# A change to a kernel

A Trainium2 kernel in Tile for eight cores. Each change is traced through the code before it is run; then its result is given, and at the end why.

## The inputs

From the reference program:

~~~python
kernel_name = 'mk_sandwich_d1_jaxref_r4_9863d5'
~~~

The reference program's inputs, by name, type and shape, before any split over the cores:

~~~text
L0_attn_hidden_states: bfloat16 [2, 2048, 1024]
L0_attn_w_qkv: bfloat16 [1536, 1024]
L0_attn_b_qkv: bfloat16 [1536]
L0_attn_w_dense: bfloat16 [1024, 1024]
L0_attn_b_dense: bfloat16 [1024]
L0_ffn_W_base: bfloat16 [1024, 1024]
L0_ffn_b_base: bfloat16 [1024]
L0_ffn_W_router: bfloat16 [8, 1024]
L0_ffn_A: bfloat16 [8, 16, 1024]
L0_ffn_B: bfloat16 [8, 1024, 16]
~~~

## The kernel

This version passes the check below. Parts that the changes do not touch are left out, as marked.

~~~python
import functools
import itertools
import numpy as np
import ml_dtypes
from concourse import mybir
import concourse.bass as bass
from concourse.masks import make_identity
ACT = mybir.ActivationFunctionType
ALU = mybir.AluOpType
F32 = mybir.dt.float32
BF = mybir.dt.bfloat16
ALL8 = ("core_a", "core_b", "hbm")
EPS = 1e-5
SM_SCALE = 1.0 / 32.0
PACE = 0.55
WARM = 0.16
SAFE_LO, SAFE_HI = 1e-25, 1e25
def input_shard_spec():
    return {
        "L0_attn_hidden_states": ("core_a", None, None),
        "L0_attn_w_qkv": (None, ALL8),
        "L0_attn_w_dense": (None, ("core_a", "core_b")),
        "L0_ffn_W_base": (None, ALL8),
        "L0_ffn_W_router": (None, ALL8),
        "L0_ffn_A": (None, None, ALL8),
        "L0_ffn_B": (None, ALL8, None),
    }
def _rope_table():
    inv = (1.0 / 1000000.0 ** (np.arange(0, 32, 2, dtype=np.float32) / 32)).astype(np.float32)
    d = np.arange(128) % 32
    tab = np.zeros((4, 128, 2, 512), np.float32)
    for c in range(4):
        tok = ((4 * np.arange(8)[:, None] + c) * 64 + np.arange(64)[None, :]).reshape(-1).astype(np.float32)
        ang = (tok[None, :] * inv[d % 16][:, None]).astype(np.float32)
        tab[c, :, 0] = np.cos(ang)
        tab[c, :, 1] = np.where(d < 16, -1.0, 1.0)[:, None] * np.sin(ang)
    return tab.reshape(4, 128, 2, 4, 128).transpose(0, 1, 3, 2, 4).astype(ml_dtypes.bfloat16)
def _consts():
    t = np.zeros((128, 320), np.float32)
    for k in range(128):
        t[k, k] = 1.0
        t[k, 128 + (k ^ 16)] = 1.0
        t[k, 256 + k % 64 + 1 : 320] = -1e30
    return t.astype(ml_dtypes.bfloat16)
def _select():
    t = np.zeros((16, 8, 128), np.float32)
    for g in range(8):
        t[g, g] = 1.0
        t[8 + g, g] = 1.0
    return t.astype(ml_dtypes.bfloat16)
def kernel(tc, ins, outs):
# ... lines 52 to 57 left out
    out = outs[0]
    G = [list(range(8))]
    pid_sp = nc.sync.partition_id()
    pid_dv = nc.vector.partition_id()
    rope_dram = nc.inline_tensor(_rope_table(), name="rope_tab")
    const_dram = nc.inline_tensor(_consts(), name="const_tab")
    sel_dram = nc.inline_tensor(_select(), name="sel_tab")
    c_sp = nc.sync.snap(pid_sp % 4)
    c_dv = nc.vector.snap(pid_dv % 4)
    b4_sp = nc.sync.snap(pid_sp // 4 * 4)
    b4_dv = nc.vector.snap(pid_dv // 4 * 4)
    VG = nc.dram_tensor("vgather", [8, 9, 64, 264], BF)
    OL = [nc.dram_tensor("olast%d" % n, [8, 128, 512], BF) for n in range(2)]
    OB = [nc.dram_tensor("ogather%d" % t, [8, 128, 1024], BF) for t in range(4)]
    with (
        tc.tile_pool(name="const", bufs=1) as cst,
        tc.tile_pool(name="wts", bufs=1) as wts,
        tc.tile_pool(name="work", bufs=2) as wk,
        tc.tile_pool(name="pp", bufs=4) as ppool,
        tc.tile_pool(name="small", bufs=3) as sm,
        tc.tile_pool(name="psS", bufs=2, space=bass.MemoryType.PSUM) as psS,
        tc.tile_pool(name="psV", bufs=2, space=bass.MemoryType.PSUM) as psV,
        tc.tile_pool(name="psO", bufs=1, space=bass.MemoryType.PSUM) as psO,
    ):
        WKV = wts.tile([128, 8, 512], BF, name="WKV")
        WQ = wts.tile([128, 8, 1024], BF, name="WQ")
        WD = wts.tile([128, 8, 1024], BF, name="WD")
        WF = wts.tile([128, 8, 1288], BF, name="WF")
        KG = wts.tile([128, 72, 2, 64], BF, name="KG")
        KGv = KG[:].rearrange("p (r b) h k -> p r b (h k)", r=8)
        FL = wts.tile([128, 8, 16], BF, name="FL")
        shared = [WKV[:], WQ[:], WD[:], WF[:], KG[:], FL[:], VG[:]] + [o[:] for o in OB + OL]
        with tc.collective(replica_groups=G, shared_outs=shared, sems=22) as cc:
            sems = list(cc.sems)
            def bcast(dst, src, pattern, acq):
                s = sems.pop(0)
                inc = cc.remote_dma_broadcast_einops(dst, src, remote_sem=s, repeat=pattern)
                cc.wait_inc(s, inc, acquire=[acq])
            warm_in = cst.tile([1, 8], F32, name="warm_in")
            ctab = cst.tile([128, 320], BF, name="ctab")
            ident, perm, cmask = ctab[:, 0:128], ctab[:, 128:256], ctab[:, 256:320]
            w_nat = wts.tile([96, 16, 128], BF, name="w_nat")
            wv = w_qkv[:, :].rearrange("(k e p) f -> p e k f", k=8, e=2)
            wnv = w_nat[:].rearrange("p (k e) f -> p e k f", e=2)
            nc.scalar.dma_start(out=wnv[:, 1], in_=wv[:, 1])
            nc.scalar.dma_start(out=ctab[:], in_=const_dram[:, :])
            nc.vector.memset(warm_in[:], 0.0)
            nc.scalar.activation(out=warm_in[:], in_=warm_in[:], func=ACT.Exp)
            xt = wts.tile([128, 4, 1024], BF, name="xt")
            xv = x_in[0].rearrange("(t jj c i) f -> c jj i t f", c=4, i=64, jj=2)
            def load_x(lo, hi):
                for jj in range(2):
                    nc.sync.dma_start(
                        out=xt[jj * 64 : jj * 64 + 64, lo:hi, :],
                        in_=xv[bass.ds(c_sp, 1), jj, :, lo:hi].rearrange("c i t f -> (c i) t f"),
                    )
            zero = cst.tile([64, 264], BF, name="zero")
            nc.gpsimd.memset(zero[:], 0.0)
            load_x(0, 1)
            nc.sync.dma_start(out=wnv[:, 0], in_=wv[:, 0])
            nc.sync.dma_start(out=VG[:, 0, :, :].rearrange("r p f -> p r f"), in_=zero[:].unsqueeze(1).broadcast_to([64, 8, 264]))
            brow = cst.tile([12, 128], BF, name="brow")
            bview = b_qkv[:].rearrange("(h k s d) -> h s k d", h=2, k=4, s=6, d=32)
            for h in range(2):
                nc.sync.dma_start(out=brow[h * 6 : h * 6 + 6, :].rearrange("o (k d) -> o k d", k=4), in_=bview[h])
            bv = cst.tile([1, 256], BF, name="bv")
# ... lines 124 to 127 left out
            ones1 = cst.tile([1, 128], BF, name="ones1")
            nc.gpsimd.memset(ones1[:], 1.0)
            onesb = cst.tile([128, 128], BF, name="onesb")
            nc.gpsimd.memset(onesb[:], 1.0)
            euler = cst.tile([128, 1], F32, name="euler")
            nc.gpsimd.memset(euler[:], float(np.e))
            mhalf = cst.tile([128, 1], F32, name="mhalf")
            nc.gpsimd.memset(mhalf[:], -0.5)
            iota8 = cst.tile([128, 8], F32, name="iota8")
            for e in range(8):
                nc.gpsimd.memset(iota8[:, e : e + 1], float(e))
            nc.gpsimd.memset(KGv[:, :, 0, :], 0.0)
            pend, clock, last_tag = [], [0], [None]
            def banks(*tags):
                turn = itertools.cycle(tags)
                def get(dt_, n):
                    tag = next(turn)
                    while any(p[2] == tag for p in pend):
                        pend.pop(0)[1]()
                    last_tag[0] = tag
                    t_ = (psV if tag == "acc" else psO).tile([128, 512], F32, tag=tag, name="p_" + tag)
                    return t_[:].bitcast(dt_)[:, :n] if dt_ != F32 else t_[:, :n]
                get.skip = lambda: next(turn)
                return get
            bank_a, bank_b, bank_all = banks("oA"), banks("oB"), banks("oA", "oB", "acc", "acc")
            def stage(n):
                return wk.tile([128, 1288], BF, tag="stage", name="stage", bufs=3)[:, :n]
            order = tc.manual_schedule()
            order.__enter__()
            def warm(n):
                ps = psS.tile([128, 1024], F32, tag="S", name="warm")
                for _ in range(n):
                    nc.tensor.matmul(ps[:, 0:320], lhsT=ident, rhs=ctab[:], start=True, stop=True)
            ptw = [None, None]
            for e in (1, 0):
                ptw[e] = psS.tile([128, 1024], F32, tag="S", name="ptw")[:].bitcast(BF)[:, 0:1024]
                for n in range(8):
                    nc.tensor.transpose(ptw[e][:, n * 96 : n * 96 + 96], w_nat[:, 2 * n + e, :], ident[0:96, 0:96])
            ev, od = (p[:, 0:768].rearrange("p (k s d) -> p s k d", k=8, s=3) for p in ptw)
            mkv = stage(512)
            nc.scalar.copy(out=mkv[:, 0:256].rearrange("p (k d) -> p k d", k=8), in_=od[:, 1])
            nc.vector.tensor_copy(out=mkv[:, 256:512].rearrange("p (k d) -> p k d", k=8), in_=od[:, 2])
            bcast(WKV[:], mkv, "R p c -> S p R c", WKV[:])
            mq = stage(1024)
            mqv = mq.rearrange("p (h b k d) -> p h b k d", h=2, b=4, k=4)
            for h in range(2):
                for s in range(4):
                    srcq = (ev[:, s] if s < 3 else od[:, 0]).rearrange("p (h k) d -> p h k d", h=2)
                    nc.scalar.copy(out=mqv[:, h, (s % 2) * 2 + s // 2], in_=srcq[:, h])
                wq = WQ[:, :, h * 512 : h * 512 + 512]
                bcast(wq, mq[:, h * 512 : h * 512 + 512], "R p c -> S p R c", wq)
            rope = cst.tile([128, 4, 2, 128], BF, name="rope")
            def load_rope(lo, hi):
                nc.sync.dma_start(
                    out=rope[:, lo:hi], in_=rope_dram[bass.ds(c_sp, 1), :, lo:hi].rearrange("c p t s i -> (c p) t s i")
                )
            def behind(src_, *dsts):
                for dst in dsts:
                    nc.vector.tensor_scalar(out=dst, in0=src_, scalar1=0.0, scalar2=None, op0=ALU.mult)
            behind(mkv[0:1, 0:1], rope[0:1, 0, 0, 0:1], xt[0:1, 1, 0:1], xt[64:65, 1, 0:1])
            load_rope(0, 2)
            load_x(1, 2)
            biasT = cst.tile([128, 10], F32, name="biasT")
# ... lines 191 to 199 left out
            def rstd_of(mv):
                r = sm.tile([128, 1], F32, tag="rstd", name="rstd")
                ve = sm.tile([128, 1], F32, tag="ve", name="ve")
                nc.vector.tensor_scalar(out=ve[:], in0=mv[:, 1:2], scalar1=EPS, scalar2=None, op0=ALU.add)
                nc.gpsimd.tensor_tensor(out=r[:], in0=ve[:], in1=mhalf[:], op=ALU.pow)
                return r
            def stats():
                return sm.tile([128, 2, 6], F32, tag="st", name="st")
            def moments(st):
                mv = sm.tile([128, 2], F32, tag="mv", name="mv")
                nc.vector.bn_aggr(out=mv[:], in_=st[:].rearrange("p a b -> p (a b)"))
                return mv[:, 0:1], rstd_of(mv)
            def scaled(dst, src, mr):
                nc.vector.tensor_scalar(
                    out=dst, in0=src, scalar1=mr[0], scalar2=mr[1][:], op0=ALU.subtract, op1=ALU.mult
                )
            def half(n):
                return slice(n * 512, n * 512 + 512)
            def transposed(dst, src, pt, act=False):
                for n in range(2):
                    for k in range(4 * n, 4 * n + 4):
                        nc.tensor.transpose(pt[:, k * 128 : k * 128 + 128], src[:, k * 128 : k * 128 + 128], ident)
                    if act:
                        d = dst[:, 4 * n : 4 * n + 4].rearrange("p k c -> p (k c)")
                        if n == 0:
                            nc.scalar.copy(out=d, in_=pt[:, half(n)])
                        else:
                            nc.vector.tensor_copy(out=d, in_=pt[:, half(n)])
                if not act:
                    nc.vector.tensor_copy(out=dst.rearrange("p k c -> p (k c)"), in_=pt)
            class Rope:
                def __init__(self, dst3, ps, bias_cols, nblk, t, act):
                    self.dst3, self.ps, self.nblk, self.t = dst3, ps, nblk, t
                    self.qb = wk.tile([128, 512], BF, tag="qb", name="qb")[:, : 128 * nblk]
                    if act:
                        for b in range(nblk):
# ... lines 236 to 238 left out
                            )
                    else:
                        nc.vector.tensor_tensor(
                            out=self.blocks(self.qb),
# ... lines 243 to 246 left out
                def blocks(self, a):
                    return a.rearrange("p (b t) -> p b t", b=self.nblk)
                def turn(self):
                    nblk = self.nblk
                    nc.tensor.matmul(self.ps, lhsT=perm, rhs=self.qb, start=True, stop=True)
                    t1 = wk.tile([128, 512], BF, tag="t1", name="t1")[:, : 128 * nblk]
                    t2 = wk.tile([128, 512], BF, tag="t2", name="t2")[:, : 128 * nblk]
                    cos = rope[:, self.t, 0].unsqueeze(1).broadcast_to([128, nblk, 128])
                    sin = rope[:, self.t, 1].unsqueeze(1).broadcast_to([128, nblk, 128])
                    nc.vector.tensor_tensor(out=self.blocks(t1), in0=self.blocks(self.qb), in1=cos, op=ALU.mult)
                    nc.vector.tensor_tensor(out=self.blocks(t2), in0=self.blocks(self.ps), in1=sin, op=ALU.mult)
                    four = lambda a: a.rearrange("p (b j q) -> p b j q", b=nblk, j=2)
                    nc.vector.tensor_tensor(out=self.dst3, in0=four(t1), in1=four(t2), op=ALU.add)
            VGf = VG[:, :, :, :].rearrange("r b p f -> (r b) p f")
            src_dv, src_sp = [], []
            for r in range(4):
# ... lines 263 to 271 left out
            KX = wts.tile([128, 2, 2, 64], BF, name="KX")
            VX56 = wts.tile([128, 264], BF, name="VX56")
            VX7 = wts.tile([128, 264], BF, name="VX7")
            def later(f):
                pend.append((clock[0] + 2, f, last_tag[0]))
            def settle(every=False):
                while pend and (every or pend[0][0] <= clock[0]):
                    pend.pop(0)[1]()
            def norm_stats(t):
                st = stats()
                for n in range(2):
                    nc.vector.bn_stats(out=st[:, n, :], in_=xt[:, t, half(n)])
                return moments(st)
            def norm_scale(t, mr):
                xn = wk.tile([128, 1024], BF, tag="xn", name="xn")
                scaled(xn[:], xt[:, t, :], mr)
                return xn
            def norm_turn(t, xn, ps, act=False):
                xT = wts.tile([128, 8, 128], BF, name="xnT%d" % t)
                transposed(xT[:], xn[:], ps(BF, 1024), act)
                xnT[t] = xT
            def piece(t, ps, act=False):
# ... lines 294 to 305 left out
                kown = wk.tile([128, 2, 2, 64], BF, tag="kown", name="kown")
# ... lines 307 to 324 left out
                vown = wk.tile([128, 8, 33], BF, tag="vown", name="vown")
# ... lines 326 to 332 left out
                def rest():
                    if not act:
                        turn.turn()
                        ksend()
                    bcast(vdst, vown[:].rearrange("p k d -> p (k d)"), "R p f -> S R p f", vdst)
                    sent.add(t)
# ... lines 339 to 343 left out
            def gather(t):
                kd = wts.tile([128, 2, 2, 4, 64], BF, name="Kd%d" % t)
                vd = wts.tile([128, 2, 2, 264], BF, name="Vd%d" % t)
# ... lines 347 to 366 left out
            bd_b = cst.tile([128, 1024], BF, name="bd_b")
            bb_b = cst.tile([128, 1024], BF, name="bb_b")
            nat = {}
            def load_tail():
                wd_nat = nat["wd_nat"] = wts.tile([128, 8, 2, 64], BF, name="wd_nat")
# ... lines 372 to 377 left out
                wb_nat = nat["wb_nat"] = wts.tile([128, 8, 128], BF, name="wb_nat")
                nc.sync.dma_start(out=wb_nat[:], in_=W_base[:, :].rearrange("(n p) d -> p n d", p=128))
                a_nat = nat["a_nat"] = wts.tile([128, 128], BF, name="a_nat")
                nc.sync.dma_start(out=a_nat[:], in_=A_in[:, :, :].rearrange("e r d -> (e r) d"))
                r_nat = nat["r_nat"] = wts.tile([8, 128], BF, name="r_nat")
                nc.sync.dma_start(out=r_nat[:], in_=W_router[:, :])
                bb_nat = nat["bb_nat"] = wts.tile([128, 8, 16], BF, name="bb_nat")
                nc.sync.dma_start(out=bb_nat[:], in_=B_in[:, :, :].rearrange("e o r -> o e r"))
                nc.sync.dma_start(out=bd_b[:], in_=b_dense[:].rearrange("(o f) -> o f", o=1).broadcast_to([128, 1024]))
                nc.sync.dma_start(out=bb_b[:], in_=b_base[:].rearrange("(o f) -> o f", o=1).broadcast_to([128, 1024]))
            def tail_weights(ps):
                yield ("gap", 4)
                wd_nat, wb_nat, a_nat, r_nat, bb_nat = (nat[k] for k in ("wd_nat", "wb_nat", "a_nat", "r_nat", "bb_nat"))
                md = stage(1024)
                pt = ps(BF, 1024)
                for n in range(8):
                    nc.tensor.transpose(
                        pt[:, n * 128 : n * 128 + 128], wd_nat[:, n].rearrange("p k d -> p (k d)"), ident
                    )
                nc.vector.tensor_copy(out=md, in_=pt)
                yield 0.5
                bcast(WD[:], md, "R p f -> S p R f", WD[:])
                yield ("gap", 1)
                mf = stage(1288)
                pt = ps(BF, 1024)
                for n in range(8):
                    nc.tensor.transpose(pt[:, n * 128 : n * 128 + 128], wb_nat[:, n], ident)
                nc.vector.tensor_copy(out=mf[:, 0:1024], in_=pt)
                yield 0.5
                yield ("gap", 1)
                pt = ps(BF, 1024)
                nc.tensor.transpose(pt[:, 0:128], a_nat[:], ident)
                nc.tensor.transpose(pt[:, 128:136], r_nat[:], ident[0:8, 0:8])
                nc.tensor.transpose(pt[:, 136:264], bb_nat[:].rearrange("p e r -> p (e r)"), ident)
                nc.vector.tensor_copy(out=mf[:, 1024:1288], in_=pt[:, 0:264])
                yield 0.2
                bcast(WF[:], mf, "R p f -> S p R f", WF[:])
                yield ("gap", 6)
                sent.add("weights")
            QT = [wts.tile([128, 2, 2, 4, 64], BF, name="QT%d" % t) for t in range(4)]
            def project_half(t, h, ps, act=False):
                bank = ps(F32, 512)
                for blk in range(4):
                    c0 = (h * 4 + blk) * 128
                    for k in range(8):
                        nc.tensor.matmul(
                            bank[:, blk * 128 : blk * 128 + 128],
                            lhsT=WQ[:, k, c0 : c0 + 128],
                            rhs=xnT[t][:, k, :],
                            start=(k == 0),
# ... lines 428 to 430 left out
                turn = Rope(QT[t][:, :, h].rearrange("p j b q -> p b j q"), bank, biasT[:, 4 * h : 4 * h + 4], 4, t, act)
                later(lambda: (turn.turn(), turned.add((t, h))))
            PX = [wts.tile([128, 1024], BF, name="PX%d" % u) for u in range(2)]
            REC = wts.tile([128, 16, 8], F32, name="REC")
            ctxT = {}
            def attention(slots, maxima=None):
                todo = []
                step = 0
                def flush(upto):
                    while todo and todo[0][0] <= upto:
                        todo.pop(0)[1]()
                for j in slots:
                    t, jj = j // 2, j % 2
                    if jj == 0:
                        ctxT[t] = wk.tile([128, 8, 128], BF, tag="ctxT", name="ctxT", bufs=4)
                    yield ("slot", j)
                    mrow = maxima(j) if maxima is not None else None
                    for u in range(2):
                        tiles = [(j, 0), (j, 1)] + [(i, a) for i in range(max(0, j - 3), j) for a in range(2)]
                        if j == 5 or j == 7:
                            tiles.append("x")
                        if j == 6:
                            tiles.append("x6")
                        grp = Group(j, u, len(tiles))
                        diag = None
                        for n, tl in enumerate(tiles):
                            if tl == "x6" and mrow is None:
                                part = (PX[u][64:128], VX56[64:128])
                            else:
                                part = scores(j, u, tl, mrow)
                                step += 1
                            last = n == len(tiles) - 1
                            if n == 0:
                                diag = part
                            else:
                                todo.append((step + 2, functools.partial(grp.weigh, *part)))
                            if last:
                                todo.append((step + 2, functools.partial(grp.weigh, *diag)))
                                todo.append((step + 2, grp.normalise))
                                todo.append((step + 4, grp.transpose))
                            flush(step)
                            yield None
                flush(step + 9)
            def scores(j, u, tl, mrow):
                t, jj = j // 2, j % 2
                q = QT[t]
                S = psS.tile([128, 1024], F32, tag="S", name="S")
                krows = slice(0, 128)
                if mrow is None and spent[0] < WARM:
                    n = int((WARM - spent[0]) * 1950)
                    nc.tensor.matmul(S[:, 0:n], lhsT=ident, rhs=WKV[:, 0, 0:n], start=True, stop=True)
                spent[0] = 0.0
                if mrow is not None and tl == "x" and j == 5:
                    krows = slice(0, 64)
                elif tl == "x6":
                    krows = slice(64, 128)
                last = mrow is None
                for h in range(2):
                    for bk in range(2):
                        r = 2 * u + bk
                        rows = slice(32 * r, 32 * r + 32)
                        o = S[:, bk * 512 + h * 256 : bk * 512 + h * 256 + 256]
                        rhs = q[rows, jj, h].rearrange("p b q -> p (b q)")
                        if tl == "x" and j == 5 or tl == "x6":
                            mine = slice(64, 128) if tl == "x6" else slice(0, 64)
                            nc.tensor.matmul(o[mine], lhsT=KX[rows, h, 0, :], rhs=rhs, start=True, stop=last)
                            if mrow is None:
                                rhs6 = QT[3][rows, 0, h].rearrange("p b q -> p (b q)")
                                nc.tensor.matmul(o[64:128], lhsT=KX[rows, h, 0, :], rhs=rhs6, start=True, stop=True)
                        elif tl == "x":
                            nc.tensor.matmul(
                                o, lhsT=KX[rows, h].rearrange("p n k -> p (n k)"), rhs=rhs, start=True, stop=last
                            )
                        else:
                            i, a = tl
                            lk = Kd[i][rows, h, 2 * a : 2 * a + 2, :].rearrange("p r k -> p (r k)")
                            nc.tensor.matmul(o, lhsT=lk, rhs=rhs, start=True, stop=last)
                        if mrow is not None:
                            for p in range(2):
                                g = bk * 4 + h * 2 + p
                                nc.tensor.matmul(
                                    S[krows, g * 128 : g * 128 + 128],
                                    lhsT=SEL[0][:, g, krows],
                                    rhs=mrow[u][:],
                                    start=False,
                                    stop=True,
                                    skip_group_check=True,
                                )
                if mrow is not None:
                    nc.vector.tensor_scalar(
                        out=S[krows, :], in0=S[krows, :], scalar1=2000.0, scalar2=None, op0=ALU.min
                    )
                if tl == "x" and j == 5 and mrow is None:
                    P = PX[u]
                elif tl == (j, 0):
                    P = ppool.tile([128, 1024], BF, tag="Pd", name="Pd", bufs=2)
                else:
                    P = ppool.tile([128, 1024], BF, tag="P", name="P")
                nc.scalar.activation(out=P[krows, :], in_=S[krows, :], func=ACT.Exp, scale=SM_SCALE)
                if tl == (j, 0):
                    nc.gpsimd.affine_select(
                        out=P[0:64, :],
                        in_=P[0:64, :],
                        pattern=[[0, 16], [1, 64]],
                        compare_op=ALU.is_ge,
                        fill=0.0,
                        base=0,
                        channel_multiplier=-1,
                    )
                if tl == "x" and j == 5:
                    return P[0:64], VX56[0:64]
                if tl == "x6":
                    return P[64:128], VX56[64:128]
                if tl == "x":
                    return P[:], VX7[:]
                return P[:], Vd[tl[0]][:, tl[1], :]
            class Group:
                def __init__(self, j, u, count):
                    self.j, self.u, self.count, self.n = j, u, count, 0
                    self.bank = None
                def weigh(self, P, V):
                    if self.bank is None:
                        self.bank = psV.tile([128, 512], F32, tag="acc", name="acc")
# ... lines 554 to 568 left out
                def normalise(self):
                    rec = REC[:, 2 * self.j + self.u, :].unsqueeze(2)
                    nc.vector.reciprocal(out=rec, in_=self.acc[:, :, 32:33])
                    self.cn = wk.tile([128, 8, 32], BF, tag="cn", name="cn")
                    nc.vector.tensor_tensor(
                        out=self.cn[:], in0=self.acc[:, :, 0:32], in1=rec.broadcast_to([128, 8, 32]), op=ALU.mult
                    )
                def transpose(self):
                    t, jj = self.j // 2, self.j % 2
                    pt = self.bank[:, 264:392].bitcast(BF)
                    cf = self.cn[:].rearrange("p g d -> p (g d)")
                    for h in range(2):
                        nc.tensor.transpose(pt[:, h * 128 : h * 128 + 128], cf[:, h * 128 : h * 128 + 128], ident)
                    dst = ctxT[t][:].rearrange("p (h u e) t -> p u h e t", h=2, u=2)[:, self.u]
                    nc.vector.tensor_copy(
                        out=dst[:, :, :, jj * 64 : jj * 64 + 64], in_=pt.rearrange("p (h e q) -> p h e q", h=2, e=2)
                    )
                    done.add((self.j, self.u))
            done, SEL, spent = set(), [None], [0.0]
            def row_maxima(j):
                t, jj = j // 2, j % 2
                out_ = []
                for u in range(2):
                    mneg = sm.tile([128, 8], F32, tag="mneg", name="mneg")
                    for bk in range(2):
                        rows = slice(32 * (2 * u + bk), 32 * (2 * u + bk) + 32)
                        for h in range(2):
                            for p in range(2):
                                g = bk * 4 + h * 2 + p
                                lq = QT[t][rows, jj, h, 2 * p : 2 * p + 2, :].rearrange("p e q -> p (e q)")
                                S = psS.tile([128, 1024], F32, tag="S", name="S")
# ... lines 600 to 609 left out
                                m2 = sm.tile([128, 2], F32, tag="m2", name="m2")
# ... lines 611 to 624 left out
                    mhl = sm.tile([128, 16], BF, tag="mhl", name="mhl")
# ... lines 626 to 629 left out
                    mT = sm.tile([16, 128], BF, tag="mT", name="mT")
# ... lines 631 to 633 left out
            def route(hp):
                lg = sm.tile([128, 136], F32, tag="lg", name="lg", bufs=2)
                nc.vector.tensor_copy(out=lg[:], in_=hp)
                mx = sm.tile([128, 8], F32, tag="mx", name="mx")
                ix = sm.tile([128, 8], mybir.dt.uint32, tag="ix", name="ix")
                nc.vector.max_with_indices(mx[:], ix[:], lg[:, 128:136])
                df = sm.tile([128, 1], F32, tag="df", name="df")
                nc.vector.tensor_tensor(out=df[:], in0=mx[:, 1:2], in1=mx[:, 0:1], op=ALU.subtract)
                ee = sm.tile([128, 1], F32, tag="ee", name="ee")
                nc.gpsimd.tensor_tensor(out=ee[:], in0=euler[:], in1=df[:], op=ALU.pow)
                ixf = sm.tile([128, 2], F32, tag="ixf", name="ixf")
                nc.vector.tensor_copy(out=ixf[:], in_=ix[:, 0:2])
                yield ("gap", 2)
                ep = sm.tile([128, 1], F32, tag="ep", name="ep")
                nc.vector.tensor_scalar(out=ep[:], in0=ee[:], scalar1=1.0, scalar2=0.5, op0=ALU.add, op1=ALU.mult)
                ww = sm.tile([128, 2], F32, tag="ww", name="ww")
                nc.vector.reciprocal(out=ww[:, 0:1], in_=ep[:])
                nc.vector.tensor_tensor(out=ww[:, 1:2], in0=ww[:, 0:1], in1=ee[:], op=ALU.mult)
                g1 = sm.tile([128, 8], F32, tag="g1", name="g1")
                g2 = sm.tile([128, 8], F32, tag="g2", name="g2")
# ... lines 654 to 659 left out
                hw = sm.tile([128, 128], BF, tag="hw", name="hw", bufs=2)
# ... lines 661 to 667 left out
            def post(t, fin, ps_):
                y = wk.tile([128, 1024], BF, tag="y", name="y")
# ... lines 670 to 681 left out
                yn = wk.tile([128, 1024], BF, tag="yn", name="yn")
                scaled(yn[:], y[:], mr)
                x1 = wk.tile([128, 1024], BF, tag="x1", name="x1")
# ... lines 685 to 691 left out
                xn = wk.tile([128, 1024], BF, tag="xn", name="xn")
                scaled(xn[:], x1[:], mr)
                yield ("gap", 2)
                xT = wk.tile([128, 8, 128], BF, tag="x1T", name="x1T")
# ... lines 696 to 704 left out
                y2 = wk.tile([128, 1024], BF, tag="y", name="y")
                st = stats()
                for n in range(2):
# ... lines 708 to 714 left out
                    if n == 0:
# ... lines 716 to 718 left out
                        hwT = sm.tile([128, 128], BF, tag="hwT", name="hwT", bufs=2)
                        nc.vector.tensor_copy(out=hwT[:], in_=pt)
                        ps_.skip()
                        yield ("hold", 2)
                    nc.tensor.matmul(ps, lhsT=hwT[:], rhs=WF[:, 4 * n : 4 * n + 4, 1160:1288], start=False, stop=True)
                    nc.vector.tensor_tensor(out=y2[:, half(n)], in0=ps, in1=bb_b[:, half(n)], op=ALU.add)
                    nc.vector.bn_stats(out=st[:, n, :], in_=y2[:, half(n)])
                    yield 0.27
                yield ("gap", 1)
                mr = moments(st)
                yield ("gap", 2)
                yn = wk.tile([128, 1024], BF, tag="yn", name="yn")
                scaled(yn[:], y2[:], mr)
                fin.append(wk.tile([128, 1024], BF, tag="fin", name="fin"))
                nc.vector.tensor_tensor(out=fin[0][:], in0=yn[:], in1=x1[:], op=ALU.add)
            def post_last(t, fin, between):
                ps_all = banks("acc", "acc")
                def shift_of(mr):
                    b = sm.tile([128, 1], F32, tag="shift", name="shift")
                    nc.vector.tensor_scalar(
                        out=b[:], in0=mr[0], scalar1=mr[1][:], scalar2=-1.0, op0=ALU.mult, op1=ALU.mult
                    )
                    return b
                S = psS.tile([128, 1024], F32, tag="S", name="S")
                st = stats()
                for n in range(2):
                    for k in range(8):
                        nc.tensor.matmul(S[:, half(n)], lhsT=ctxT[t][:, k, :], rhs=WD[:, k, half(n)], start=(k == 0), stop=False)
                    nc.tensor.matmul(S[:, half(n)], lhsT=ones1[:], rhs=bd_b[0:1, half(n)], start=False, stop=True)
                    nc.vector.bn_stats(out=st[:, n, :], in_=S[:, half(n)])
                    yield 1.9
                warm(14)
                mr = moments(st)
                z = wk.tile([128, 1024], BF, tag="y", name="y")
                st = stats()
                for n in range(2):
                    nc.vector.scalar_tensor_tensor(
                        out=z[:, half(n)], in0=S[:, half(n)], scalar=mr[1][:], in1=xt[:, t, half(n)], op0=ALU.mult, op1=ALU.add
                    )
                    nc.vector.bn_stats(out=st[:, n, :], in_=z[:, half(n)])
                b1 = shift_of(mr)
                mr = moments(st)
                warm(14)
                yield 1.9
                xn = wk.tile([128, 1024], BF, tag="xn", name="xn")
                for n in range(2):
                    scaled(xn[:, half(n)], z[:, half(n)], mr)
                xT = wk.tile([128, 8, 128], BF, tag="x1T", name="x1T")
                transposed(xT[:], xn[:], ps_all(BF, 1024), act=True)
                hp = ps_all(F32, 136)
                for k in range(8):
                    nc.tensor.matmul(hp, lhsT=xT[:, k, :], rhs=WF[:, k, 1024:1160], start=(k == 0), stop=(k == 7))
                S = psS.tile([128, 1024], F32, tag="S", name="S")
                for n in range(2):
                    for k in range(8):
                        nc.tensor.matmul(S[:, half(n)], lhsT=xT[:, k, :], rhs=WF[:, k, half(n)], start=(k == 0), stop=False)
                    nc.tensor.matmul(S[:, half(n)], lhsT=ones1[:], rhs=bb_b[0:1, half(n)], start=False, stop=False)
                hw = yield from route(hp)
                x1 = wk.tile([128, 1024], BF, tag="x1", name="x1")
# ... lines 778 to 781 left out
                hwT = sm.tile([128, 128], BF, tag="hwT", name="hwT", bufs=2)
                nc.vector.tensor_copy(out=hwT[:], in_=pt)
                st = stats()
                for n in range(2):
                    nc.tensor.matmul(
                        S[:, half(n)], lhsT=hwT[:], rhs=WF[:, 4 * n : 4 * n + 4, 1160:1288], start=False, stop=True
                    )
                    nc.vector.bn_stats(out=st[:, n, :], in_=S[:, half(n)])
                mr = moments(st)
                b2 = shift_of(mr)
                yn = wk.tile([128, 1024], BF, tag="yn", name="yn")
                f = wk.tile([128, 1024], BF, tag="fin", name="fin")
                nc.scalar.activation(
                    out=yn[:, half(1)], in_=S[:, half(1)], func=ACT.Identity, scale=mr[1][:], bias=b2[:]
                )
                nc.vector.scalar_tensor_tensor(
                    out=yn[:, half(0)], in0=S[:, half(0)], scalar=mr[1][:], in1=x1[:, half(0)], op0=ALU.mult, op1=ALU.add
                )
                nc.vector.tensor_scalar(out=f[:, half(0)], in0=yn[:, half(0)], scalar1=b2[:], scalar2=None, op0=ALU.add)
                nc.vector.tensor_tensor(out=f[:, half(1)], in0=yn[:, half(1)], in1=x1[:, half(1)], op=ALU.add)
                fin.append(f)
            def store(t):
                for b in range(2):
                    ov = out[b].rearrange("(j c i) f -> j c i f", c=4, i=64)
                    for jj in range(2):
                        nc.sync.dma_start(
                            out=ov[2 * t + jj], in_=OB[t][4 * b : 4 * b + 4, jj * 64 : jj * 64 + 64, :]
                        )
            def finish(t, ps):
                while "weights" not in sent or not {(2 * t + jj, u) for jj in range(2) for u in range(2)} <= done:
                    yield ("gap", 1)
                yield ("gap", 1)
                fin = []
                yield from post(t, fin, ps)
                bcast(OB[t][:, :, :], fin[0][:], "R p f -> S R p f", OB[t][:, :, :])
                store(t)
            def finish_last(t, between):
                fin = []
                yield from post_last(t, fin, between)
                for n in range(2):
                    bcast(OL[n][:, :, :], fin[0][:, half(n)], "R p f -> S R p f", OL[n][:, :, :])
                for n in range(2):
                    for b in range(2):
                        ov = out[b].rearrange("(j c i) f -> j c i f", c=4, i=64)
                        for jj in range(2):
                            (nc.sync if jj else nc.scalar).dma_start(
                                out=ov[2 * t + jj, :, :, half(n)], in_=OL[n][4 * b : 4 * b + 4, jj * 64 : jj * 64 + 64, :]
                            )
            def drain(g):
                for _ in g:
                    pass
            class Thread:
                def __init__(self, *parts):
                    self.parts, self.sleep, self.hold = list(parts), 0, False
                def advance(self):
                    while self.parts:
                        try:
                            got = next(self.parts[0])
                        except StopIteration:
                            self.parts.pop(0)
                            self.hold = False
                            continue
                        if isinstance(got, tuple):
                            self.sleep = got[1]
                            self.hold = got[0] == "hold"
                            return None
                        self.hold = True
                        return got
                    self.sleep = 1 << 30
                    return None
            def gathers():
                yield ("gap", 2)
                gather(1)
                yield ("gap", 0)
                for t in (2, 3):
                    while t not in sent:
                        yield ("gap", 1)
                    yield ("gap", 7)
                    gather(t)
                    yield ("gap", 0)
            def run(g):
                while True:
                    try:
                        next(g)
                    except StopIteration as stop:
                        return stop.value
            def queries(t, ps):
                for h in range(2):
                    yield from project_half(t, h, ps)
                    yield ("gap", 0)
            def keys(t, ps):
                mr = norm_stats(t)
                yield ("gap", 2)
                xn = norm_scale(t, mr)
                yield ("gap", 2)
                norm_turn(t, xn, ps)
                yield 0.5
                yield ("gap", 2)
                yield from piece(t, ps)
                yield ("gap", 0)
            warm(8)
            norm_turn(0, norm_scale(0, norm_stats(0)), bank_all, True)
            kown0 = run(piece(0, bank_all, True))
            behind(kown0[0:1, 0, 0, 0:1], xt[0:1, 2, 0:1], xt[64:65, 2, 0:1], rope[0:1, 2, 0, 0:1])
            load_x(2, 4)
            load_rope(2, 4)
            gather(0)
            run(project_half(0, 0, bank_all, True))
            run(project_half(0, 1, bank_all, True))
            mr1 = norm_stats(1)
            settle(True)
            norm_turn(1, norm_scale(1, mr1), bank_all, True)
            run(piece(1, bank_all, True))
            load_tail()
            bank_ab = banks("oA", "oB")
            threads = [
                Thread(gathers()),
                Thread(queries(1, bank_ab), keys(2, bank_ab), tail_weights(bank_ab), queries(2, bank_ab)),
                Thread(finish(0, bank_ab)),
                Thread(keys(3, bank_ab), queries(3, bank_ab)),
                Thread(finish(1, bank_ab)),
                Thread(finish(2, bank_ab)),
            ]
            def advance_all(credit):
                for th in threads:
                    th.sleep -= 1
                settle()
                for th in threads:
                    if holder[0] not in (None, th):
                        continue
                    while credit > 0 and th.sleep <= 0:
                        cost = th.advance()
                        holder[0] = th if th.hold else None
                        if cost is None:
                            break
                        credit -= cost
                        spent[0] += cost
                return credit
            credit, holder = 0.0, [None]
            for got in attention(range(8)):
                if got is not None:
                    while got[1] not in Kd or not {(got[1] // 2, 0), (got[1] // 2, 1)} <= turned:
                        print("forced", got, len(turned), list(Kd))
                        clock[0] += 1
                        advance_all(0.6)
                    continue
                clock[0] += 1
                credit = advance_all(min(credit + PACE, 1.0))
            def check_range():
                rr = sm.tile([128, 2], F32, tag="rr", name="rr")
                recf = REC[:].rearrange("p n g -> p (n g)")
                nc.vector.tensor_reduce(out=rr[:, 0:1], in_=recf, axis=mybir.AxisListType.X, op=ALU.min)
                nc.vector.tensor_reduce(out=rr[:, 1:2], in_=recf, axis=mybir.AxisListType.X, op=ALU.max)
                bad = sm.tile([128, 2], BF, tag="bad", name="bad")
                nc.vector.tensor_scalar(
                    out=bad[:, 0:1], in0=rr[:, 0:1], scalar1=SAFE_LO, scalar2=0.0, op0=ALU.is_ge, op1=ALU.is_equal
                )
                nc.vector.tensor_scalar(
                    out=bad[:, 1:2], in0=rr[:, 1:2], scalar1=SAFE_HI, scalar2=0.0, op0=ALU.is_le, op1=ALU.is_equal
                )
                fps = bank_a(F32, 2)
                nc.tensor.matmul(fps, lhsT=onesb[:], rhs=bad[:], start=True, stop=True)
                fl = sm.tile([128, 16], BF, tag="fl", name="fl")
                nc.gpsimd.memset(fl[:], 0.0)
                nc.vector.tensor_copy(out=fl[:, 0:2], in_=fps)
                bcast(FL[:], fl[:], "R p f -> S p R f", FL[:])
                fsum = sm.tile([128, 1], F32, tag="fsum", name="fsum")
                nc.vector.tensor_reduce(
                    out=fsum[:], in_=FL[:].rearrange("p r f -> p (r f)"), axis=mybir.AxisListType.X, op=ALU.add
                )
                flag = sm.tile([128, 1], mybir.dt.int32, tag="flag", name="flag")
                nc.vector.tensor_copy(out=flag[:], in_=fsum[:])
                flags.append(flag)
            flags = []
            last = finish_last(3, check_range)
            rest = True
            while last is not None or rest:
                if last is not None:
                    try:
                        next(last)
                    except StopIteration:
                        last = None
                rest = any(th.parts for th in threads)
                for _ in range(3):
                    clock[0] += 1
                    advance_all(0.6)
            flag = flags[0]
            order.__exit__(None, None, None)
            unsafe = nc.values_load(flag[0:1, 0:1], min_val=0, max_val=4096)
            with tc.If(unsafe > 0):
# ... lines 972 to 974 left out
                VM = [(VMa, VMb)[i // 4][:, (i % 4) * 256 : (i % 4) * 256 + 256] for i in range(8)]
                VMX = VMb[:, 1024:1280]
# ... lines 977 to 990 left out
                for t in range(4):
                    drain(attention((2 * t, 2 * t + 1), row_maxima))
                    fin = []
                    drain(post(t, fin, bank_ab))
                    total += cc.remote_dma_broadcast_einops(
                        OB[t][:, :, :], fin[0][:], remote_sem=again, repeat="R p f -> S R p f"
                    )
                cc.wait_inc(again, total, acquire=[o[:] for o in OB])
                for t in range(4):
                    store(t)
~~~

## The check

Each version is built for the chip and then run in the instruction-level simulator with its race detector on. The run must end, and the outputs must be finite and agree with the reference within bounds. A version can fail by a data race, a semaphore race, a deadlock, NaN or inf, wrong values, a read of memory that it has not written, or a refusal by the build. The simulator fills memory that was never written with NaN and refuses most reads of bytes that still belong to an earlier tile. Tile gives a tile its slot at its first write; tiles of one tag take their slots in the order in which the code first writes them, while other ready work may be reordered; a deadlock over slots is found when the kernel is built.

## Change 1, to the kernel above

~~~diff
--- before.py
+++ after.py
@@ -13,7 +13,7 @@
 EPS = 1e-5
 SM_SCALE = 1.0 / 32.0
 PACE = 0.55
-WARM = 0.16
+WARM = 0.2
 SAFE_LO, SAFE_HI = 1e-25, 1e25
 def input_shard_spec():
     return {
@@ -67,7 +67,6 @@
     b4_sp = nc.sync.snap(pid_sp // 4 * 4)
     b4_dv = nc.vector.snap(pid_dv // 4 * 4)
     VG = nc.dram_tensor("vgather", [8, 9, 64, 264], BF)
-    OL = [nc.dram_tensor("olast%d" % n, [8, 128, 512], BF) for n in range(2)]
     OB = [nc.dram_tensor("ogather%d" % t, [8, 128, 1024], BF) for t in range(4)]
     with (
         tc.tile_pool(name="const", bufs=1) as cst,
@@ -86,13 +85,13 @@
         KG = wts.tile([128, 72, 2, 64], BF, name="KG")
         KGv = KG[:].rearrange("p (r b) h k -> p r b (h k)", r=8)
         FL = wts.tile([128, 8, 16], BF, name="FL")
-        shared = [WKV[:], WQ[:], WD[:], WF[:], KG[:], FL[:], VG[:]] + [o[:] for o in OB + OL]
+        shared = [WKV[:], WQ[:], WD[:], WF[:], KG[:], FL[:], VG[:]] + [o[:] for o in OB]
         with tc.collective(replica_groups=G, shared_outs=shared, sems=22) as cc:
             sems = list(cc.sems)
-            def bcast(dst, src, pattern, acq):
+            def bcast(dst, src, pattern, *acq):
                 s = sems.pop(0)
                 inc = cc.remote_dma_broadcast_einops(dst, src, remote_sem=s, repeat=pattern)
-                cc.wait_inc(s, inc, acquire=[acq])
+                cc.wait_inc(s, inc, acquire=list(acq))
             warm_in = cst.tile([1, 8], F32, name="warm_in")
             ctab = cst.tile([128, 320], BF, name="ctab")
             ident, perm, cmask = ctab[:, 0:128], ctab[:, 128:256], ctab[:, 256:320]
@@ -155,7 +154,7 @@
             order = tc.manual_schedule()
             order.__enter__()
             def warm(n):
-                ps = psS.tile([128, 1024], F32, tag="S", name="warm")
+                ps = psO.tile([128, 512], F32, tag="oA", name="warm")
                 for _ in range(n):
                     nc.tensor.matmul(ps[:, 0:320], lhsT=ident, rhs=ctab[:], start=True, stop=True)
             ptw = [None, None]
@@ -468,8 +467,11 @@
                                 todo.append((step + 2, functools.partial(grp.weigh, *diag)))
                                 todo.append((step + 2, grp.normalise))
                                 todo.append((step + 4, grp.transpose))
-                            flush(step)
-                            yield None
+                            if tl != "x6" or mrow is not None:
+                                due = step % 2 == 0 or mrow is not None
+                            if due:
+                                flush(step)
+                                yield None
                 flush(step + 9)
             def scores(j, u, tl, mrow):
                 t, jj = j // 2, j % 2
@@ -479,7 +481,7 @@
                 if mrow is None and spent[0] < WARM:
                     n = int((WARM - spent[0]) * 1950)
                     nc.tensor.matmul(S[:, 0:n], lhsT=ident, rhs=WKV[:, 0, 0:n], start=True, stop=True)
-                spent[0] = 0.0
+                spent[0] = max(spent[0] - WARM, 0.0)
                 if mrow is not None and tl == "x" and j == 5:
                     krows = slice(0, 64)
                 elif tl == "x6":
@@ -813,19 +815,20 @@
                 yield ("gap", 1)
                 fin = []
                 yield from post(t, fin, ps)
-                bcast(OB[t][:, :, :], fin[0][:], "R p f -> S R p f", OB[t][:, :, :])
+                bcast(OB[t][:, :, :], fin[0][:], "R p f -> S R p f", OB[t][:, :, :], *((WQ[:],) if t == 2 else ()))
                 store(t)
             def finish_last(t, between):
                 fin = []
                 yield from post_last(t, fin, between)
                 for n in range(2):
-                    bcast(OL[n][:, :, :], fin[0][:, half(n)], "R p f -> S R p f", OL[n][:, :, :])
+                    bcast(WQ[:, :, half(n)], fin[0][:, half(n)], "R p f -> S p R f", WQ[:, :, half(n)])
                 for n in range(2):
                     for b in range(2):
                         ov = out[b].rearrange("(j c i) f -> j c i f", c=4, i=64)
                         for jj in range(2):
                             (nc.sync if jj else nc.scalar).dma_start(
-                                out=ov[2 * t + jj, :, :, half(n)], in_=OL[n][4 * b : 4 * b + 4, jj * 64 : jj * 64 + 64, :]
+                                out=ov[2 * t + jj, :, :, half(n)].rearrange("c i f -> i c f"),
+                                in_=WQ[jj * 64 : jj * 64 + 64, 4 * b : 4 * b + 4, half(n)],
                             )
             def drain(g):
                 for _ in g:
@@ -896,15 +899,21 @@
             bank_ab = banks("oA", "oB")
             threads = [
                 Thread(gathers()),
-                Thread(queries(1, bank_ab), keys(2, bank_ab), tail_weights(bank_ab), queries(2, bank_ab)),
+                Thread(
+                    queries(1, bank_ab),
+                    keys(2, bank_ab),
+                    tail_weights(bank_ab),
+                    queries(2, bank_ab),
+                    keys(3, bank_ab),
+                    queries(3, bank_ab),
+                ),
                 Thread(finish(0, bank_ab)),
-                Thread(keys(3, bank_ab), queries(3, bank_ab)),
                 Thread(finish(1, bank_ab)),
                 Thread(finish(2, bank_ab)),
             ]
-            def advance_all(credit):
+            def advance_all(credit, steps=1):
                 for th in threads:
-                    th.sleep -= 1
+                    th.sleep -= steps
                 settle()
                 for th in threads:
                     if holder[0] not in (None, th):
@@ -915,18 +924,17 @@
                         if cost is None:
                             break
                         credit -= cost
-                        spent[0] += cost
+                        spent[0] = min(spent[0] + cost, 2 * WARM)
                 return credit
             credit, holder = 0.0, [None]
             for got in attention(range(8)):
                 if got is not None:
                     while got[1] not in Kd or not {(got[1] // 2, 0), (got[1] // 2, 1)} <= turned:
-                        print("forced", got, len(turned), list(Kd))
                         clock[0] += 1
                         advance_all(0.6)
                     continue
-                clock[0] += 1
-                credit = advance_all(min(credit + PACE, 1.0))
+                clock[0] += 2
+                credit = advance_all(min(credit + 2 * PACE, 1.5), 2)
             def check_range():
                 rr = sm.tile([128, 2], F32, tag="rr", name="rr")
                 recf = REC[:].rearrange("p n g -> p (n g)")
~~~

### Trace

1. Hunks in order.
 - `WARM` goes from 0.16 to 0.2, which changes the dummy matmul width.
 - `OL` (two DRAM gather buffers) is removed, also from `shared`.
 - `bcast` takes several acquire views.
 - `warm` moves from `psS` tag "S" to `psO` tag "oA" (`bufs=1`), 512 columns.
 - `attention` flushes and yields only on even steps when `mrow is None`.
 - `spent` carries over instead of being reset.
 - `OB[2]`'s wait also acquires `WQ`. `finish_last` broadcasts into the halves of `WQ` and stores from it.
 - `keys(3)` and `queries(3)` go to the end of thread 1.
 - `advance_all` gets `steps`, the clock moves by 2, the credit becomes `2 * PACE` capped at 1.5, and the print goes.

2. Dummy matmul. `n = int((WARM - spent[0]) * 1950)` is at most 390 columns. The S tile's first bank holds 512 fp32 and `WKV[:, 0]` has 512 columns. `spent` stays in [0, 0.4]. The real matmuls follow with `start=True`, so the dummy result is overwritten. Closed.

3. P tiles. Does pairing hold more than 4 tiles of tag "P"? A tile of odd step s has its `weigh` due at s+2 and is flushed at s+3. Scores s, s+1, s+2 and s+3 are issued before that flush, so four are live and `bufs=4` holds them. The next tile, s+4, comes after the flush that weighs s and s+1. An even s is flushed at s+2. Exactly enough.

4. Pd, `bufs=2`. For j=0: u=0 takes step 1 and its last tile is step 2, so the diagonal weigh is due at 4. u=1 takes step 3, and the third Pd is at step 5, after flush(4). From j=1 on a group has at least 4 steps. For j=5, u=0 runs steps 57 to 65, due 67, flushed at 68. The next Pd is at 66 and the one after at 75. Closed.

5. "acc" and "cn", two buffers each. Group 1 of j=0 first weighs at 4 and transposes at 6. Group 2 first weighs at 6 and transposes at 8. Group 3 first weighs at 8. `todo` is first in, first out. A transpose due at L+4 stands ahead of the next group's first weigh, itself due at L+4, so no third bank is wanted before the first is finished. Closed.

6. `due` for "x6". With `mrow is None` it keeps the previous value. j=6 starts at step 75, and u=0 ends its eight scored tiles at 82, so `due` is true, with one additional flush and yield. For u=1 the last is 90, again even. `due` is set at n=0 in every group, so it is never unbound. The final `flush(step + 9)` empties the rest.

7. `WQ` as destination, shapes. `fin[0][:, half(n)]` is [128, 512] and `WQ[:, :, half(n)]` is [128, 8, 512]; "R p f -> S p R f" places rank R on the middle axis, as the weight broadcast does. The store reads `WQ[jj*64:jj*64+64, 4b:4b+4, half(n)]` = [64, 4, 512] into `c i f -> i c f` = [64, 4, 512]. Partitions come from dim 0, as the Trainium skill requires, and the source is SBUF. The values match the old `OL[n][4b+c, jj*64+i]`.

8. `WQ` as destination, order. Can core A write a peer's `WQ` while the peer still projects queries? The last printed use of `WQ` is `project_half(3, h)`. In `scores`, j=5's "x" reads `rhs6 = QT[3][rows, 0, h]`, so QT[3] feeds slot 5. `finish(2)` demands (4,u) and (5,u) in `done`. Those need the queries(3) matmuls, and the skill states that MATMULs complete in program order. The peer's `fin` depends on later matmuls, and only then does its OB[2] broadcast go out. A waits for all OB[2] arrivals, and that wait acquires `WQ[:]`, so A's later broadcast into `WQ` is traced behind it. The chain closes, provided `finish(2)` is issued before `finish_last`'s broadcasts.

9. Is it issued before? Slot 5 ends at step 74; its transposes are due at 78. Steps 78 to 108 give about 30 × 0.55 = 16 credit, then three advances of 0.6 after each `next(last)`. Of `last`'s yields, two halves, one after the second `warm(14)` and route's ("gap", 2) print. One post on the tensor engine is roughly two rounds of 16 matmuls of 512 columns, about 7 µs, plus gaps. Room appears to exist, though `post`'s costs are partly left out.

10. `QT[3]` before its first read. Slot 5's guard checks only `(got[1] // 2, h)`, that is t=2, so nothing forces queries(3). The first read is at step 65: 4+8+12+16+16+9. Credit by then is 65 × 0.55 = 35.7. Thread 1 stands before every finish thread, so it loses time only to gaps and to a holder. Its work: three `queries` of 64 matmuls of 128 columns at about 0.056 µs, 3.6 each, two `keys` of about 2.5 and tail 1.2, altogether about 17. Gaps: 12 in the tail and 6 per `keys`, plus the zero gaps. At 2 sleeps a trip, that is near 24 steps besides a pair for each of the zero gaps. The sum falls near 31 + 38 = 69 with no overlap, while credit saved in a gap, up to 1.5, shortens it. `finish(0)` may hold for a while once "weights" is sent. This is tight.

11. Correction to step 10: the forced loop's guard also stands before slots 2 and 4. Slot 4 (step 41) is entered only when both halves of t=2 are turned, so queries(2) is surely done there. From there to step 65, 24 steps give 13 credit. `keys(3)` and `queries(3)` need about 6.1 credit and 6 gap sleeps plus pairs, with finish(0) holding part of the time between its gaps. Some slack remains. The exact costs in `piece` and `project_half` are left out, so no failure follows from printed lines.

12. `warm` on "oA". Its tile bypasses `get`, which settles `pend` of that tag. `warm(8)` at the start has no pending turn. In `post_last` the calls come on the third `next(last)`, after six advances of clock and `settle`, and the queries threads have ended, so no turn is pending. Can a finish thread hold an "oA" accumulator across a yield (`("hold", 2)` in `post`) at that moment? `next(last)` ignores `holder`, so an open tile with later matmuls would be a slot deadlock. It needs finish(2) unfinished after attention plus six advances; step 9 puts it likely complete, but not proved. Tensor writes to the new bank stand in one queue, with no second engine reading the warm tile.

13. Semaphores. The count of `bcast` calls is unchanged: two `OL` become two `WQ`, against `sems=22`. Each has its own semaphore. `*acq` keeps old callers valid. No printed leftover reference to `OL` exists.

14. Weighing. Buffers, shapes, semaphores and the `WQ` handshake close. The remaining doubts are schedule counts: a "oA" clash of `warm` with a late finish(2), a build deadlock, first if it occurs; and a late QT[3]. Neither follows from printed lines. The riskiest new access is the remote write into `WQ`, closed by the additional acquire on `OB[2]`'s wait. The forecast is a pass.

Verdict before the run: it passes the check (chance of passing: 71 in 100).

### Result

The version read memory that it had not written, or went out of bounds.

~~~text
concourse.bass_interp.WorkerFailure: Worker process crashed during simulation: 1 (exit code 1), 2 (exit code 1), 3 (exit code 1), 4 (exit code 1), 5 (exit code 1), 6 (exit code 1), 7 (exit code 1), 8 (exit code 1)
Worker 1 raised RuntimeError: Attempt to read data for sbuf tensor QT3_227 (id: 36) accessed memory that's uninitialized
(The other workers' errors are in this exception's `raised`, and on stderr.)
~~~

## Trying a fix

Step 10 found it: `rhs6` reads `QT[3]`, the message's QT3_227, while slot 5's guard names only t=2. `queries(3)`, moved to the end of thread 1, comes too late. Slot 5 must demand both t=3 halves. `finish_last` likewise trusts counts for step 8's order on `WQ`.

~~~diff
--- before.py
+++ after.py
@@ -821,4 +821,6 @@
                 fin = []
                 yield from post_last(t, fin, between)
+                while any(th.parts for th in threads):
+                    yield 0.0
                 for n in range(2):
                     bcast(WQ[:, :, half(n)], fin[0][:, half(n)], "R p f -> S p R f", WQ[:, :, half(n)])
@@ -930,5 +932,6 @@
             for got in attention(range(8)):
                 if got is not None:
-                    while got[1] not in Kd or not {(got[1] // 2, 0), (got[1] // 2, 1)} <= turned:
+                    need = (2, 3) if got[1] == 5 else (got[1] // 2,)
+                    while got[1] not in Kd or not {(b, h) for b in need for h in range(2)} <= turned:
                         clock[0] += 1
                         advance_all(0.6)
~~~

An entry enters `turned` only after `turn.turn()` has issued its write of `QT[3]`, so slot 5 can no longer read it first. The forced loop moves the clock and every thread, and needs nothing from slot 5, so it ends. The loop before the `WQ` broadcasts ends once finish(2) has issued its own broadcast. No buffer or semaphore is added. Left is a hidden fault: `warm` on "oA" meeting an open accumulator of a late post. Chance of passing: 80 in 100.

The patched version passed the check.

The run confirms the guard: slot 5's read of `QT[3]` now follows its write, which cures the fault; the patched version was not run on a chip. Waiting at slot entry, from step 57, is earlier than the first read at 65 and gives up that overlap. The `WQ` hunk was not tested alone, and waits for every thread where `finish(2)` would do. `warm` on "oA" still bypasses `holder`.

## Why change 1 failed

The rule comes from the code's order: Tile derives waits from recorded accesses, and a read written down before its producer gets no wait on it. The matmul takes whatever lies there. Before the change, a separate `Thread(keys(3, bank_ab), queries(3, bank_ab))` let the producer run beside thread 1; only credit protected the read then too. A chip (not run) would exponentiate such scores into slot 6's probabilities.

The trace in hindsight. Step 11 went wrong. Step 10's own estimate landed at about 69, past the step of the read; step 11 then granted slack. It gave 24 steps 13 credit (12 trips of 1.1 make 13.2) against 6.1 for `keys(3)` and `queries(3)`, with only `finish(0)` competing. But `tail_weights` runs `sent.add("weights")` before `queries(2)`, and slots 0 to 3 end at step 40, so `Thread(finish(1, bank_ab))` became eligible in that stretch too. At step 9's figure of about 7 per post, two posts exceed the remaining 7.1. No printed line ordered the write before the read, so an estimate could not close the step.

Step 8 gives a wrong reason for a true order: slot 5's read of `QT[3]` did not make the matmuls of `queries(3)` come first. Slot 6's guard did, in the failing version too. It demands both t=3 halves in `turned` after step 74, and the last transpose of slot 5, which completes (5,u) in `done`, is due at 78.

Step 12's `warm` on "oA" stands unchanged in the patched version, which ran clean.

To carry over. When a change moves a producer behind other work in a hand-interleaved schedule, list every read of its tile and check that fixed program order or a guard on that tile's index puts the write first; a read one slot ahead, such as `QT[3]` in slot 5, is not covered by its slot's usual guard, and a credit estimate does not cover it either.
